# Selective-scan layer kernel: state carry moved from the scan's initial operand into the decay tile, with new C-row loads, buffer counts and slot schedule

A Trainium2 kernel in Tile, reviewed for correctness before it was run.

## The reference

~~~python
import numpy as np
import jax
import jax.numpy as jnp
def _softmax(x, axis=-1):
    return jax.nn.softmax(x, axis=axis)
def _gelu(x):
    return jax.nn.gelu(x, approximate=True)
def _silu(x):
    return jax.nn.silu(x)
def _sigmoid(x):
    return jax.nn.sigmoid(x)
def _layernorm(x, axis=-1, eps=1e-05):
    m = jnp.mean(x, axis=axis, keepdims=True)
    v = jnp.var(x, axis=axis, keepdims=True)
    return (x - m) / jnp.sqrt(v + eps)
def _scatter_add(tgt, idx, src, axis=0):
    return tgt.at[idx].add(src)
def _segment_sum(src, seg, n):
    return jax.ops.segment_sum(src, seg, n)
kernel_name = 'mk_seq_preln_d1_jaxref_r2_0b256b'
def setup_inputs(seed: int=0):
    np.random.seed(seed)
    _w = jnp.asarray
    def _L0_attn_setup():
        import jax, jax.numpy as jnp
        import numpy as np
        D_MODEL = 512
        D_STATE = 16
        DT_RANK = 64
        DT_MIN, DT_MAX = (0.001, 0.1)
        def _s6(x, A_log, D, x_proj_w, dt_proj_w, dt_proj_b):
            A = -jnp.exp(A_log)
            xp = jnp.einsum('bld,ed->ble', x, x_proj_w)
            d_rank = xp[..., :DT_RANK]
            Bm = xp[..., DT_RANK:DT_RANK + D_STATE]
            Cm = xp[..., DT_RANK + D_STATE:]
            delta = jax.nn.softplus(jnp.einsum('blr,dr->bld', d_rank, dt_proj_w) + dt_proj_b)
            deltaA = jnp.exp(jnp.einsum('bld,dn->bldn', delta, A))
            deltaB_u = jnp.einsum('bld,bln,bld->bldn', delta, Bm, x)
            def step(h, inp):
                dA_t, dBu_t, C_t = inp
                h = dA_t * h + dBu_t
                y = jnp.einsum('bdn,bn->bd', h, C_t)
                return (h, y)
            b, l, d = x.shape
            h0 = jnp.zeros((b, d, D_STATE), x.dtype)
            _, ys = jax.lax.scan(step, h0, (deltaA.transpose(1, 0, 2, 3), deltaB_u.transpose(1, 0, 2, 3), Cm.transpose(1, 0, 2)))
            y = ys.transpose(1, 0, 2) + x * D
            return y
        key = jax.random.key(seed)
        ks = jax.random.split(key, 6)
        x = jax.random.normal(ks[0], (2, 1024, D_MODEL), jnp.float32)
        A_log = jax.random.normal(ks[1], (D_MODEL, D_STATE), jnp.float32)
        D = jax.random.normal(ks[2], (D_MODEL,), jnp.float32)
        x_proj_w = jax.random.normal(ks[3], (DT_RANK + 2 * D_STATE, D_MODEL), jnp.float32) * D_MODEL ** (-0.5)
        dt_init_std = DT_RANK ** (-0.5)
        dt_proj_w = jax.random.uniform(ks[4], (D_MODEL, DT_RANK), jnp.float32, -dt_init_std, dt_init_std)
        dt = jnp.exp(jax.random.uniform(ks[5], (D_MODEL,), jnp.float32) * (np.log(DT_MAX) - np.log(DT_MIN)) + np.log(DT_MIN))
        dt_proj_b = dt + jnp.log(-jnp.expm1(-dt))
        return {'x': x, 'A_log': A_log, 'D': D, 'x_proj_w': x_proj_w, 'dt_proj_w': dt_proj_w, 'dt_proj_b': dt_proj_b}
    _L0_attn_in = _L0_attn_setup()
    def _L0_ffn_setup():
        import jax, jax.numpy as jnp
        import numpy as np
        B, S, IN, OUT = (4, 4096, 512, 512)
        EPS = 1e-06
        def _xla_quantized_matmul(x2d, weight_q, weight_scale):
            amax = jnp.max(jnp.abs(x2d), axis=-1, keepdims=True)
            x_scale = jnp.maximum(amax, EPS) / 127.0
            x_q = jnp.clip(jnp.round(x2d / x_scale), -128, 127).astype(jnp.int8)
            acc = jax.lax.dot_general(x_q, weight_q, (((1,), (1,)), ((), ())), preferred_element_type=jnp.int32)
            return acc.astype(jnp.float32) * x_scale * weight_scale[None, :]
        key = jax.random.key(seed)
        k1, k2, k3, k4 = jax.random.split(key, 4)
        x = jax.random.normal(k1, (B, S, IN), dtype=jnp.float32)
        weight_q = jax.random.randint(k2, (OUT, IN), -128, 128, dtype=jnp.int32).astype(jnp.int8)
        weight_scale = jax.random.uniform(k3, (OUT,), dtype=jnp.float32, minval=0.001, maxval=0.01)
        bias = jax.random.normal(k4, (OUT,), dtype=jnp.float32) * 0.01
        return {'x': x, 'weight_q': weight_q, 'weight_scale': weight_scale, 'bias': bias}
    _L0_ffn_in = _L0_ffn_setup()
    _d = {'L0_attn_x': _L0_attn_in['x'], 'L0_attn_A_log': _L0_attn_in['A_log'], 'L0_attn_D': _L0_attn_in['D'], 'L0_attn_x_proj_w': _L0_attn_in['x_proj_w'], 'L0_attn_dt_proj_w': _L0_attn_in['dt_proj_w'], 'L0_attn_dt_proj_b': _L0_attn_in['dt_proj_b'], 'L0_ffn_weight_q': _L0_ffn_in['weight_q'], 'L0_ffn_weight_scale': _L0_ffn_in['weight_scale'], 'L0_ffn_bias': _L0_ffn_in['bias']}
    _x0 = _d['L0_attn_x']
    _d['L0_attn_x'] = jax.random.normal(jax.random.fold_in(jax.random.key(seed), 1), (8, 2048, 512), dtype=_x0.dtype)
    del _x0
    return _d
def reference(L0_attn_x, L0_attn_A_log, L0_attn_D, L0_attn_x_proj_w, L0_attn_dt_proj_w, L0_attn_dt_proj_b, L0_ffn_weight_q, L0_ffn_weight_scale, L0_ffn_bias):
    def _L0_attn_ref(x, A_log, D, x_proj_w, dt_proj_w, dt_proj_b):
        import jax, jax.numpy as jnp
        import numpy as np
        D_MODEL = 512
        D_STATE = 16
        DT_RANK = 64
        DT_MIN, DT_MAX = (0.001, 0.1)
        def _s6(x, A_log, D, x_proj_w, dt_proj_w, dt_proj_b):
            A = -jnp.exp(A_log)
            xp = jnp.einsum('bld,ed->ble', x, x_proj_w)
            d_rank = xp[..., :DT_RANK]
            Bm = xp[..., DT_RANK:DT_RANK + D_STATE]
            Cm = xp[..., DT_RANK + D_STATE:]
            delta = jax.nn.softplus(jnp.einsum('blr,dr->bld', d_rank, dt_proj_w) + dt_proj_b)
            deltaA = jnp.exp(jnp.einsum('bld,dn->bldn', delta, A))
            deltaB_u = jnp.einsum('bld,bln,bld->bldn', delta, Bm, x)
            def step(h, inp):
                dA_t, dBu_t, C_t = inp
                h = dA_t * h + dBu_t
                y = jnp.einsum('bdn,bn->bd', h, C_t)
                return (h, y)
            b, l, d = x.shape
            h0 = jnp.zeros((b, d, D_STATE), x.dtype)
            _, ys = jax.lax.scan(step, h0, (deltaA.transpose(1, 0, 2, 3), deltaB_u.transpose(1, 0, 2, 3), Cm.transpose(1, 0, 2)))
            y = ys.transpose(1, 0, 2) + x * D
            return y
        return _s6(x, A_log, D, x_proj_w, dt_proj_w, dt_proj_b)
    def _L0_ffn_ref(x, weight_q, weight_scale, bias):
        import jax, jax.numpy as jnp
        import numpy as np
        B, S, IN, OUT = (4, 4096, 512, 512)
        EPS = 1e-06
        def _xla_quantized_matmul(x2d, weight_q, weight_scale):
            amax = jnp.max(jnp.abs(x2d), axis=-1, keepdims=True)
            x_scale = jnp.maximum(amax, EPS) / 127.0
            x_q = jnp.clip(jnp.round(x2d / x_scale), -128, 127).astype(jnp.int8)
            acc = jax.lax.dot_general(x_q, weight_q, (((1,), (1,)), ((), ())), preferred_element_type=jnp.int32)
            return acc.astype(jnp.float32) * x_scale * weight_scale[None, :]
        orig_shape = x.shape
        x2d = x.reshape(-1, orig_shape[-1])
        out = _xla_quantized_matmul(x2d, weight_q, weight_scale)
        out = out.reshape(*orig_shape[:-1], out.shape[-1])
        out = out + bias
        return out
    x = L0_attn_x
    x = x + _L0_attn_ref(_layernorm(x, axis=-1), L0_attn_A_log, L0_attn_D, L0_attn_x_proj_w, L0_attn_dt_proj_w, L0_attn_dt_proj_b)
    x = x + _L0_ffn_ref(_layernorm(x, axis=-1), L0_ffn_weight_q, L0_ffn_weight_scale, L0_ffn_bias)
    return x
_drawn_inputs = setup_inputs
def setup_inputs(seed=0):
    import zlib
    import numpy as np
    out = dict(_drawn_inputs(seed))
    spreads = {}
    factors = {'L0_ffn_bias': 62.251}
    for name, (base, spread) in spreads.items():
        noise = np.random.default_rng([zlib.crc32(name.encode()), seed]).standard_normal(out[name].shape)
        drawn = base * np.exp(spread * noise) if base else spread * noise
        out[name] = jnp.asarray(drawn.astype(out[name].dtype))
    for name, factor in factors.items():
        out[name] = (out[name] * factor).astype(out[name].dtype)
    return out
~~~

## The kernel before

This version passed the check below.

~~~python
from contextlib import ExitStack
import concourse.bass as bass
import concourse.tile as tile
from concourse import mybir
from concourse.bass import ds, ts
from concourse.masks import make_identity
from concourse._compat import with_exitstack
F32 = mybir.dt.float32
BF16 = mybir.dt.bfloat16
I8 = mybir.dt.int8
I32 = mybir.dt.int32
AF = mybir.ActivationFunctionType
ALU = mybir.AluOpType
AX = mybir.AxisListType
P = 128
HALF = 64
T = 512
LN_EPS = 1e-05
Q_EPS = 1e-06
ROUND = 12582912.0
DIAG_STATES = [1, 3, 5, 9, 10, 13]
PREP_AT = dict(
    stats=(-54, -53, -52, -50),
    aggregate=(-50, -48, -46, -45),
    rstd=-37,
    norm=(6, 6, 7, 10),
    xnt_pe=(10, 12, 13, 15),
    xnt_act=(12, 13, 15, 17),
    xp_pe=(17, 18, 21, 21),
    xp_act=24,
    bt_pe=26,
    bt_act=26,
    dt_pe=(27, 30, 31, 32),
    softplus=(27, 30, 32, 34),
    dlt_pe=(36, 38, 40, 42),
    du=(37, 39, 41, 43),
)
POST_AT = dict(
    load=(-10, 3),
    residual=(10, 13, 14, 14),
    stats=(15, 17, 19, 23),
    aggregate=(19, 22, 22, 24),
    rstd=27,
    norm=(29, 29, 29, 34),
    amax=(31, 36),
    scales=37,
    inverses=41,
    add_bias=(30, 38),
    rnd=(47, 47, 49, 49),
    q_pe=(48, 53, 59, 65),
    q_act=(51, 55, 60, 66),
    o_pe=(57, 62, 68, 71),
    o_out=(59, 64, 70, 73),
    add_x1=(65, 75),
    store=(75, 79),
    add_x=(-1, 0, 8, 10),
)
LATE_AT = dict(
    load=(-9, -4),
    residual=(10, 11, 11, 14),
    stats=(14, 18, 20, 20),
    aggregate=(18, 19, 20, 21),
    rstd=21,
    norm=(24, 25, 27, 30),
    amax=(28, 31),
    scales=32,
    inverses=34,
    add_bias=(33, 36),
    rnd=(37, 39, 39, 43),
    q_pe=(38, 41, 46, 50),
    q_act=(41, 42, 47, 51),
    o_pe=(44, 48, 52, 54),
    o_out=(46, 50, 54, 56),
    add_x1=(55, 60),
    store=(60, 64),
    add_x=(0, 1, 9, 10),
)
Y_BEHIND = 11
LAST_LOAD = (30, 56)
LAST_ADD_X = (50, 52, 61, 62)
SKIP_AT = (44, 46, 55, 57)
EXP_NONE = (6, 8, 9, 11, 12, 16, 18, 20, 28, 29, 30, 31, 32, 33, 34, 37, 45, 50, 51, 54, 56, 62)
EXP_TWO = (0, 1, 3, 4, 10, 15, 19, 22, 23, 24, 35, 36, 39, 41, 42, 43, 46, 53, 57, 58, 61, 63)
@with_exitstack
def kernel_body(
    ctx: ExitStack,
    tc: tile.TileContext,
    x: bass.AP,
    a_log: bass.AP,
    d_skip: bass.AP,
    xproj_t: bass.AP,
    dtproj_t: bass.AP,
    dt_b: bass.AP,
    wq_t: bass.AP,
    w_scale: bass.AP,
    bias: bass.AP,
    out: bass.AP,
):
    nc = tc.nc
    B, L, DM = x.shape
    N = a_log.shape[1]
    R = dtproj_t.shape[0]
    E = xproj_t.shape[1]
    OUT = w_scale.shape[0]
    ND = DM // P
    NT = T // P
    G = 4
    NG = N // G
    NPAIR = N // 2
    CPB = L // T
    NCHUNK = B * CPB
    assert OUT == T == DM
    xf = x.flatten_outer_dims().rearrange("(k c p) d -> k p c d", p=P, c=NT)
    of = out.flatten_outer_dims()
    const = ctx.enter_context(tc.tile_pool(name="const", bufs=1))
    xpool = ctx.enter_context(tc.tile_pool(name="xp", bufs=3))
    chan = ctx.enter_context(tc.tile_pool(name="chan", bufs=2))
    bcp = ctx.enter_context(tc.tile_pool(name="bc", bufs=3))
    work = ctx.enter_context(tc.tile_pool(name="work", bufs=2))
    small = ctx.enter_context(tc.tile_pool(name="small", bufs=6))
    dram = ctx.enter_context(tc.tile_pool(name="dram", bufs=2, space=bass.MemoryType.DRAM))
    diagd = ctx.enter_context(tc.tile_pool(name="diagd", bufs=1, space=bass.MemoryType.DRAM))
    ps_y = ctx.enter_context(tc.tile_pool(name="ps_y", bufs=1, space=bass.MemoryType.PSUM))
    ps_b = ctx.enter_context(tc.tile_pool(name="ps_b", bufs=3, space=bass.MemoryType.PSUM))
    ps_m = ctx.enter_context(tc.tile_pool(name="ps_m", bufs=1, space=bass.MemoryType.PSUM))
    pin = tc.keep_in_program_order
    xn = {}
    def load_x(k):
        t = xpool.tile([P, NT, DM], F32, tag="x", name=f"x_{k}")
        pin(nc.sync.dma_start(out=t, in_=xf[k]))
        xn[k] = t
    x_0 = xpool.tile([P, NT, DM], F32, tag="x", name="x_0")
    for i in range(NT):
        pin(nc.sync.dma_start(out=x_0[:, i, :], in_=xf[0][:, i, :]))
    xn[0] = x_0
    nhalf = const.tile([P, 2 * NT], F32, name="nhalf")
    pin(nc.gpsimd.memset(nhalf, -0.5))
    ident = const.tile([P, P], F32, name="ident")
    make_identity(nc, ident)
    alog_sb = const.tile([P, ND, N], F32, name="alog_sb")
    pin(nc.scalar.dma_start(out=alog_sb, in_=a_log.rearrange("(c p) n -> p c n", p=P)))
    xproj_sb = const.tile([P, ND, E], F32, name="xproj_sb")
    pin(nc.scalar.dma_start(out=xproj_sb, in_=xproj_t.rearrange("(c p) e -> p c e", p=P)))
    warm = small.tile([P, 2 * NT], F32, tag="warm", bufs=1, name="warm")
    pin(nc.scalar.activation(warm, nhalf, AF.Exp))
    dtproj_sb = const.tile([P, DM], F32, name="dtproj_sb")
    pin(nc.gpsimd.memset(dtproj_sb, 0.0))
    pin(nc.sync.dma_start(out=dtproj_sb[:R], in_=dtproj_t))
    xp = const.tile([P, T], F32, name="xp")
    pin(nc.gpsimd.memset(xp, 0.0))
    dtb_sb = const.tile([P, ND], F32, name="dtb_sb")
    pin(nc.sync.dma_start(out=dtb_sb, in_=dt_b.rearrange("(c p) -> p c", p=P)))
    dsk_sb = const.tile([P, ND], F32, name="dsk_sb")
    pin(nc.sync.dma_start(out=dsk_sb, in_=d_skip.rearrange("(c p) -> p c", p=P)))
    for k in range(1, min(3, NCHUNK)):
        load_x(k)
    wq_i32 = work.tile([P, ND, OUT // 4], I32, tag="hc", bufs=3, name="wq_i32")
    pin(nc.sync.dma_start(out=wq_i32, in_=wq_t.rearrange("(c p) o -> p c o", p=P)))
    zeros = work.tile([P, T], F32, tag="hc", bufs=3, name="zeros")
    pin(nc.vector.memset(zeros, 0.0))
    a_exp = const.tile([P, ND, N], F32, name="a_exp")
    pin(nc.scalar.activation(a_exp, alog_sb, AF.Exp))
    a_neg = const.tile([P, ND, N], F32, name="a_neg")
    diag_d = const.tile([P, ND, P], F32, name="diag_d")
    wq_sb = const.tile([P, ND, OUT], BF16, name="wq_sb")
    ws_b = const.tile([P, OUT], F32, name="ws_b")
    bias_b = const.tile([P, OUT], F32, name="bias_b")
    state = [const.tile([P, ND], F32, name=f"state_{n}") for n in range(N)]
    DIAG = DIAG_STATES
    dg_dram = [diagd.tile([len(DIAG), P, NT, P], F32, name=f"dg_{j}") for j in range(2)]
    def is_diag(k, n):
        return n in DIAG or (k == 0 and n == 0)
    def zero_diagonals(j):
        for i in range(len(DIAG)):
            pin(nc.sync.dma_start(out=dg_dram[j][i], in_=zeros.rearrange("p (i t) -> p i t", t=P)))
    def late_constants():
        pin(nc.vector.tensor_scalar(a_neg, a_exp, -1.0, None, ALU.mult))
    def gpsimd_constants():
        for d in range(ND):
            pin(
                nc.gpsimd.tensor_scalar(
                    diag_d[:, d, :], ident, dsk_sb[:, d : d + 1], None, ALU.mult
                )
            )
        pin(nc.gpsimd.tensor_copy(wq_sb, wq_i32.bitcast(I8)))
    SLOTS = N * ND
    xn_t, delta, b_t = {}, {}, {}
    cts, bcs = {}, {}
    sts = {}
    mvs, nmrs, rstds, x1, zs, qts = {}, {}, {}, {}, {}, {}
    das, pbs, bts, hs, hcs, ys = {}, {}, {}, {}, {}, {}
    def stats(key, i, src):
        if key not in mvs:
            mvs[key] = small.tile([P, 2 * NT, 2], F32, tag="mv", bufs=2, name=f"mv_{key}")
        st = small.tile([P, 6], F32, tag="st", name=f"st_{key}_{i}")
        pin(nc.vector.bn_stats(st, src))
        sts[key, i] = st
    def aggregate(key, i):
        pin(nc.vector.bn_aggr(mvs[key][:, i, :], sts.pop((key, i))))
    def rstd_of(key, first, n):
        mv = mvs.pop(key)[:, ds(first, n), :]
        ve = small.tile([P, n], F32, tag="ve", name=f"ve_{key}")
        pin(nc.gpsimd.tensor_scalar(ve, mv[:, :, 1], LN_EPS, None, ALU.add))
        rstd = small.tile([P, n], F32, tag="rstd", name=f"rstd_{key}")
        pin(nc.gpsimd.tensor_tensor(rstd, ve, nhalf[:, :n], ALU.pow))
        nm = small.tile([P, n], F32, tag="nm", name=f"nm_{key}")
        pin(nc.gpsimd.tensor_scalar(nm, mv[:, :, 0], -1.0, None, ALU.mult))
        nmr = small.tile([P, n], F32, tag="nmr", name=f"nmr_{key}")
        pin(nc.gpsimd.tensor_tensor(nmr, nm, rstd, ALU.mult))
        for i in range(n):
            nmrs[key, first + i], rstds[key, first + i] = nmr[:, i : i + 1], rstd[:, i : i + 1]
    def store_diagonals(k):
        dg = dg_dram[k % 2]
        for j, n in enumerate(DIAG):
            pin(
                nc.sync.dma_start(
                    out=bass.AP(
                        tensor=dg.tensor,
                        offset=dg.offset + j * P * NT * P,
                        ap=[[NT * P + 1, P], [P, NT]],
                    ),
                    in_=b_t[k][:, :, n],
                )
            )
    def misc(name):
        return ps_m.tile([P, T], F32, tag="ps", name=name)
    def prep(k):
        key = k - 2
        st = {}
        def norm(i):
            pin(
                nc.scalar.activation(
                    xn[k][:, i, :],
                    xn[k][:, i, :],
                    AF.Identity,
                    bias=nmrs.pop((key, NT + i)),
                    scale=rstds.pop((key, NT + i)),
                )
            )
        def xnt_pe(d):
            pt = misc(f"pxn_{k}_{d}")
            for i in range(NT):
                pin(nc.tensor.transpose(pt[:, ts(i, P)], xn[k][:, i, ts(d, P)], ident))
            st["pt", d] = pt
        def xnt_act(d):
            if d == 0:
                xn_t[k] = chan.tile([P, ND, T], F32, tag="xnT", name=f"xnT_{k}")
            pin(nc.scalar.copy(xn_t[k][:, d, :], st.pop(("pt", d))))
        def xp_pe(d):
            if d == 0:
                st["pp"] = misc(f"pxp_{k}")
            pin(
                nc.tensor.matmul(
                    st["pp"][:E],
                    lhsT=xproj_sb[:, d, :],
                    rhs=xn_t[k][:, d, :],
                    start=(d == 0),
                    stop=(d == ND - 1),
                )
            )
        def xp_act():
            pin(nc.scalar.copy(xp[:E], st.pop("pp")[:E]))
            bc = dram.tile([N, T], F32, tag="bc", name=f"bc_{k}")
            pin(nc.sync.dma_start(out=bc, in_=xp[R + N : E]))
            bcs[k] = bc
        def bt_pe():
            pt = misc(f"pbt_{k}")
            for i in range(NT):
                pin(
                    nc.tensor.transpose(
                        pt[:, ds(i * E, E)], xp[:E, ts(i, P)], ident[:E, :E]
                    )
                )
            st["pbt"] = pt
        def bt_act():
            t = chan.tile([P, NT, N], F32, tag="BT", name=f"BT_{k}")
            pin(
                nc.scalar.copy(
                    t, st.pop("pbt")[:, : NT * E].rearrange("p (i e) -> p i e", e=E)[:, :, R : R + N]
                )
            )
            b_t[k] = t
            store_diagonals(k)
        def dt_pe(d):
            pd = misc(f"pdt_{k}_{d}")
            pin(
                nc.tensor.matmul(
                    pd, lhsT=dtproj_sb[:, ts(d, P)], rhs=xp, start=True, stop=True
                )
            )
            st["pd", d] = pd
        def softplus(d):
            if d == 0:
                delta[k] = chan.tile([P, ND, T], F32, tag="delta", name=f"delta_{k}")
            pin(
                nc.scalar.activation(
                    delta[k][:, d, :], st.pop(("pd", d)), AF.Softplus, bias=dtb_sb[:, d : d + 1]
                )
            )
        def dlt_pe(i):
            pt = misc(f"pdl_{k}_{i}")
            for d in range(ND):
                pin(nc.tensor.transpose(pt[:, ts(d, P)], delta[k][:, d, ts(i, P)], ident))
            st["pdl", i] = pt
        def du(i):
            t = xn[k][:, i, :]
            pin(nc.vector.tensor_tensor(t, st.pop(("pdl", i)), t, ALU.mult))
        at = PREP_AT
        each = dict(
            stats=lambda i: stats(key, NT + i, xn[k][:, i, :]),
            aggregate=lambda i: aggregate(key, NT + i),
            norm=norm,
            xnt_pe=xnt_pe,
            xnt_act=xnt_act,
            xp_pe=xp_pe,
            dt_pe=dt_pe,
            softplus=softplus,
            dlt_pe=dlt_pe,
            du=du,
        )
        once = dict(xp_act=xp_act, bt_pe=bt_pe, bt_act=bt_act)
        if k in (1, 2):
            once["rstd"] = lambda: rstd_of(key, NT, NT)
        steps = []
        for name, step in each.items():
            for i, slot in enumerate(at[name]):
                steps.append((slot, lambda step=step, i=i: step(i)))
        for name, step in once.items():
            steps.append((at[name], step))
        return sorted(steps, key=lambda at: at[0])
    def prep_first(second):
        x = xn[0]
        mv = small.tile([P, NT, 2], F32, tag=f"mv{NT}", name="mv_0")
        ve = small.tile([P, NT], F32, tag="ve", name="ve_0")
        rstd = small.tile([P, NT], F32, tag="rstd", name="rstd_0")
        nmr = small.tile([P, NT], F32, tag="nmr", name="nmr_0")
        xnt = chan.tile([P, ND, T], F32, tag="xnT", name="xnT_0")
        xn_t[0] = xnt
        dl = chan.tile([P, ND, T], F32, tag="delta", name="delta_0")
        delta[0] = dl
        bt = chan.tile([P, NT, N], F32, tag="BT", name="BT_0")
        b_t[0] = bt
        pts, pps = {}, {}
        def measure(i):
            st = small.tile([P, 6], F32, tag="st", name=f"st_0_{i}")
            pin(nc.vector.bn_stats(st, x[:, i, :]))
            pin(nc.vector.bn_aggr(mv[:, i, :], st))
            one = slice(i, i + 1)
            pin(nc.vector.tensor_scalar(ve[:, one], mv[:, i, 1:2], LN_EPS, None, ALU.add))
            pin(nc.gpsimd.tensor_tensor(rstd[:, one], ve[:, one], nhalf[:, one], ALU.pow))
        def norm(i):
            one = slice(i, i + 1)
            pin(
                nc.vector.tensor_scalar(
                    nmr[:, one], mv[:, i, 0:1], -1.0, rstd[:, one], ALU.mult, ALU.mult
                )
            )
            pin(
                nc.scalar.activation(
                    x[:, i, :], x[:, i, :], AF.Identity, bias=nmr[:, one], scale=rstd[:, one]
                )
            )
        def turn(i):
            pt = ps_b.tile([P, T], F32, tag="b", name=f"pxn_0_{i}")
            for d in range(ND):
                pin(nc.tensor.transpose(pt[:, ts(d, P)], x[:, i, ts(d, P)], ident))
            pts[i] = pt
        def turned(i):
            pin(
                nc.scalar.copy(
                    xnt[:, :, ts(i, P)], pts.pop(i).rearrange("p (d t) -> p d t", t=P)
                )
            )
        def project(i):
            pp = misc(f"pxp_0_{i}")
            for d in range(ND):
                pin(
                    nc.tensor.matmul(
                        pp[:E, :P],
                        lhsT=xproj_sb[:, d, :],
                        rhs=xnt[:, d, ts(i, P)],
                        start=(d == 0),
                        stop=(d == ND - 1),
                    )
                )
            pin(nc.vector.tensor_copy(xp[:E, ts(i, P)], pp[:E, :P]))
        def dt(i):
            for d in range(ND):
                if i == 0:
                    if d % 2 == 0:
                        pdt = ps_y.tile([P, 2, T], F32, tag=f"y{d // 2}", name=f"pdt_0_{d // 2}")
                    pps[d] = pdt[:, d % 2, :]
                pin(
                    nc.tensor.matmul(
                        pps[d][:, ts(i, P)],
                        lhsT=dtproj_sb[:, ts(d, P)],
                        rhs=xp[:, ts(i, P)],
                        start=True,
                        stop=True,
                    )
                )
        pw = misc("pwarm")
        for _ in range(9):
            pin(nc.tensor.matmul(pw[:, :P], lhsT=ident, rhs=ident, start=True, stop=True))
        measure(0)
        measure(1)
        norm(0)
        turn(0)
        measure(2)
        norm(1)
        turn(1)
        turned(0)
        measure(3)
        norm(2)
        turn(2)
        turned(1)
        late_constants()
        norm(3)
        project(0)
        turn(3)
        turned(2)
        turned(3)
        pin(nc.scalar.activation(warm, nhalf, AF.Softplus))
        for step in second[:1]:
            step()
        project(1)
        dt(0)
        for step in second[1:2]:
            step()
        project(2)
        dt(1)
        for step in second[2:3]:
            step()
        project(3)
        bc = dram.tile([N, T], F32, tag="bc", name="bc_0")
        pin(nc.sync.dma_start(out=bc, in_=xp[R + N : E]))
        bcs[0] = bc
        pbt = ps_b.tile([P, T], F32, tag="b", name="pbt_0")
        for i in range(NT):
            pin(nc.tensor.transpose(pbt[:, ds(i * E, E)], xp[:E, ts(i, P)], ident[:E, :E]))
        pin(
            nc.vector.tensor_copy(
                bt, pbt[:, : NT * E].rearrange("p (i e) -> p i e", e=E)[:, :, R : R + N]
            )
        )
        dt(2)
        dt(3)
        load_c(0)
        for s in range(2):
            bts[s] = work.tile([P, NT, P], F32, tag="dg", bufs=2, name=f"dg_0_{s}")
            for i in range(NT):
                pin(
                    nc.gpsimd.tensor_scalar(
                        bts[s][:, i, :], ident, bt[:, i, s : s + 1], None, ALU.mult
                    )
                )
        for d in range(ND):
            pin(
                nc.scalar.activation(
                    dl[:, d, :], pps[d], AF.Softplus, bias=dtb_sb[:, d : d + 1]
                )
            )
            pt = ps_b.tile([P, T], F32, tag="b", name=f"pdl_0_{d}")
            for i in range(NT):
                pin(nc.tensor.transpose(pt[:, ts(i, P)], dl[:, d, ts(i, P)], ident))
            t = x[:, :, ts(d, P)]
            pin(nc.vector.tensor_tensor(t, pt.rearrange("p (i d) -> p i d", d=P), t, ALU.mult))
        b_pe(0)
        b_pe(1)
        plan(0, [(1, step) for step in second[3:]])
        gpsimd_constants()
        zero_diagonals(0)
        store_diagonals(0)
        pin(nc.sync.dma_start(out=ws_b, in_=w_scale.partition_broadcast(P)))
        pin(nc.sync.dma_start(out=bias_b, in_=bias.partition_broadcast(P)))
        zero_diagonals(1)
    def add_x(k, i):
        t = split(x1[k, i // 2][:, i % 2, :])
        for half in range(2):
            pin(
                nc.tensor.matmul(
                    ys[k, i // 2][:, half, i % 2, :, :],
                    lhsT=ident,
                    rhs=t[:, :, half, :],
                    start=False,
                    stop=False,
                    skip_group_check=True,
                )
            )
    def split(t):
        return t.rearrange("p (d h c) -> p d h c", h=2, c=HALF)
    def post(k):
        key = k + 1
        st = {}
        def load(j):
            t = work.tile([P, 2, DM], F32, tag="x1", bufs=3, name=f"x1_{k}_{j}")
            pin(nc.sync.dma_start(out=t, in_=xf[k][:, ds(2 * j, 2), :]))
            x1[k, j] = t
        def x1_of(i):
            return x1[k, i // 2][:, i % 2, :]
        def residual(i):
            pin(nc.scalar.copy(split(x1_of(i)), y_of(k, i)))
        def norm(i):
            if i == 0:
                zs[k] = work.tile([P, NT, DM], F32, tag="z", bufs=1, name=f"z_{k}")
            pin(
                nc.scalar.activation(
                    zs[k][:, i, :],
                    x1_of(i),
                    AF.Identity,
                    bias=nmrs.pop((key, i)),
                    scale=rstds.pop((key, i)),
                )
            )
        def add_bias(j):
            t = x1[k, j]
            b = bias_b.unsqueeze(1).to_broadcast([P, 2, OUT])
            pin(nc.gpsimd.tensor_tensor(t, t, b, ALU.add))
        def amax(j):
            if j == 0:
                st["am"] = small.tile([P, NT], F32, tag="am", name=f"am_{k}")
            two = slice(2 * j, 2 * j + 2)
            pin(
                nc.vector.tensor_reduce(
                    st["am"][:, two], zs[k][:, two, :], AX.X, ALU.max, apply_absolute_value=True
                )
            )
        def scales():
            xs = small.tile([P, NT], F32, tag="xs", name=f"xs_{k}")
            pin(nc.gpsimd.tensor_scalar(xs, st["am"], Q_EPS, 1.0 / 127.0, ALU.max, ALU.mult))
            st["xs"] = xs
        def inverses():
            rs = small.tile([P, NT], F32, tag="rs", name=f"rs_{k}")
            pin(nc.vector.reciprocal(rs, st["xs"]))
            st["rs"] = rs
        def rnd(i):
            z = zs[k][:, i, :]
            pin(nc.scalar.activation(z, z, AF.Copy, bias=ROUND, scale=st["rs"][:, i : i + 1]))
        def q_pe(i):
            pz = misc(f"pz_{k}_{i}")
            for d in range(ND):
                pin(nc.tensor.transpose(pz[:, ts(d, P)], zs[k][:, i, ts(d, P)], ident))
            st["pz", i] = pz
        def q_act(i):
            qt = work.tile([P, ND, P], BF16, tag="qT", name=f"qT_{k}_{i}")
            pin(
                nc.scalar.activation(
                    qt, st.pop(("pz", i)).rearrange("p (d t) -> p d t", t=P), AF.Copy, bias=-ROUND
                )
            )
            qts[i] = qt
        def o_pe(i):
            po = misc(f"po_{k}_{i}")
            qt = qts.pop(i)
            for d in range(ND):
                pin(
                    nc.tensor.matmul(
                        po, lhsT=qt[:, d, :], rhs=wq_sb[:, d, :], start=(d == 0), stop=(d == ND - 1)
                    )
                )
            st["po", i] = po
        def o_out(i):
            pin(
                nc.vector.scalar_tensor_tensor(
                    zs[k][:, i, :],
                    st.pop(("po", i)),
                    st["xs"][:, i : i + 1],
                    ws_b,
                    ALU.mult,
                    ALU.mult,
                )
            )
        def add_x1(j):
            o = zs[k][:, ds(2 * j, 2), :]
            pin(nc.gpsimd.tensor_tensor(o, o, x1.pop((k, j)), ALU.add))
        def store(j):
            pin(
                nc.sync.dma_start(
                    out=of[ds(k * T + 2 * j * P, 2 * P), :].rearrange("(c p) d -> p c d", p=P),
                    in_=zs[k][:, ds(2 * j, 2), :],
                )
            )
        at = POST_AT if k < NCHUNK - 2 else LATE_AT
        each = dict(
            add_x=lambda i: add_x(k, i),
            residual=residual,
            stats=lambda i: stats(key, i, x1_of(i)),
            aggregate=lambda i: aggregate(key, i),
            norm=norm,
            rnd=rnd,
            q_pe=q_pe,
            q_act=q_act,
            o_pe=o_pe,
            o_out=o_out,
        )
        pair = dict(load=load, amax=amax, add_bias=add_bias, add_x1=add_x1, store=store)
        n = 2 * NT if k + 3 < NCHUNK else NT
        once = dict(rstd=lambda: rstd_of(key, 0, n), scales=scales, inverses=inverses)
        steps = []
        for name, step in (each | pair).items():
            for i, slot in enumerate(at[name]):
                steps.append((slot, lambda step=step, i=i: step(i)))
        for name, step in once.items():
            steps.append((at[name], step))
        return sorted(steps, key=lambda at: at[0])
    LAST = NCHUNK * N
    def exp_unit(u):
        s, d = divmod(u, ND)
        if s >= LAST:
            return
        k, n = divmod(s, N)
        t = work.tile([P, T], F32, tag="da", bufs=10, name=f"da_{k}_{n}_{d}")
        pin(nc.scalar.activation(t, delta[k][:, d, :], AF.Exp, scale=a_neg[:, d, n : n + 1]))
        das[u] = t
    def bt_piece(s, i):
        if s >= LAST:
            return
        k, n = divmod(s, N)
        if is_diag(k, n):
            if i == 0:
                bts[s] = work.tile([P, NT, P], F32, tag="dg", bufs=2, name=f"dg_{k}_{n}")
                pin(nc.sync.dma_start(out=bts[s], in_=dg_dram[k % 2][DIAG.index(n)]))
            return
        if i == 0:
            bts[s] = work.tile([P, NT, DM], F32, tag="bT", bufs=3, name=f"bT_{k}_{n}")
        pin(
            nc.scalar.activation(
                bts[s][:, i, :], xn[k][:, i, :], AF.Copy, scale=b_t[k][:, i, n : n + 1]
            )
        )
    def b_pe(u):
        s, d = divmod(u, ND)
        if s >= LAST:
            return
        k, n = divmod(s, N)
        pb = ps_b.tile([P, T], F32, tag="b", name=f"pb_{k}_{n}_{d}")
        for i in range(NT):
            if is_diag(k, n):
                pin(
                    nc.tensor.matmul(
                        pb[:, ts(i, P)],
                        lhsT=xn[k][:, i, ts(d, P)],
                        rhs=bts[s][:, i, :],
                        start=True,
                        stop=True,
                    )
                )
            else:
                pin(nc.tensor.transpose(pb[:, ts(i, P)], bts[s][:, i, ts(d, P)], ident))
        pbs[u] = pb
    def scan(u):
        s, d = divmod(u, ND)
        k, n = divmod(s, N)
        if d == 0:
            hs[s] = work.tile([P, ND, T], F32, tag="h", bufs=3, name=f"h_{k}_{n}")
        pin(
            nc.vector.tensor_tensor_scan(
                hs[s][:, d, :],
                das.pop(u),
                pbs.pop(u),
                0.0 if k % CPB == 0 else state[n][:, d : d + 1],
                ALU.mult,
                ALU.add,
            )
        )
    def load_c(s):
        if s >= LAST:
            return
        k, n = divmod(s, N)
        t = bcp.tile([P, 2, T], F32, tag="c", name=f"c_{k}_{n}")
        pin(nc.sync.dma_start(out=t, in_=bcs[k][ds(n, 2), :].partition_broadcast(P)))
        cts[s // 2] = t
    def c_mult(s):
        if s < 0 or s >= LAST - 1:
            return
        k, n = divmod(s, N)
        h = hs.pop(s)
        if k % CPB != CPB - 1:
            pin(nc.gpsimd.tensor_copy(state[n], h[:, :, T - 1]))
        hc = work.tile([P, ND, T], F32, tag="hc", bufs=3, name=f"hc_{k}_{n}")
        c = cts[s // 2][:, n % 2, :]
        pin(nc.gpsimd.tensor_tensor(hc, h, c.unsqueeze(1).to_broadcast([P, ND, T]), ALU.mult))
        hcs[s] = hc
    def y_pe(s):
        if s < 0 or s >= LAST - 1:
            return
        k, n = divmod(s, N)
        for i in range(NT):
            if n == 0 and i % 2 == 0:
                ys[k, i // 2] = ps_y.tile(
                    [P, 2, 2, ND, HALF], F32, tag=f"y{i // 2}", name=f"y_{k}_{i // 2}"
                )
            for d in range(ND):
                y_halves(k, i, d, hcs[s], first=(n == 0 and i % 2 == 0 and d == 0))
    def y_halves(k, i, d, hc, first=False, last=False):
        for half in range(2):
            rows = ds(half * HALF, HALF)
            pin(
                nc.tensor.matmul(
                    ys[k, i // 2][:, half, i % 2, d, :],
                    lhsT=hc[rows, d, ts(i, P)],
                    rhs=ident[rows, rows],
                    is_transpose=True,
                    start=first,
                    stop=last,
                    skip_group_check=True,
                )
            )
    def y_of(k, i):
        return ys[k, i // 2][:, :, i % 2, :, :].rearrange("p h d c -> p d h c")
    def skip_pe(k, i):
        for d in range(ND):
            for half in range(2):
                rows = ds(half * HALF, HALF)
                pin(
                    nc.tensor.matmul(
                        ys[k, i // 2][:, half, i % 2, d, :],
                        lhsT=xn_t[k][rows, d, ts(i, P)],
                        rhs=diag_d[rows, d, rows],
                        start=False,
                        stop=False,
                        skip_group_check=True,
                    )
                )
    def finish():
        k, s = NCHUNK - 1, LAST - 1
        h = hs.pop(s)
        hc = work.tile([P, ND, T], F32, tag="hc", bufs=3, name=f"hc_{k}_{N - 1}")
        c = cts[s // 2][:, (N - 1) % 2, :]
        for d in range(ND):
            pin(nc.vector.tensor_tensor(hc[:, d, :], h[:, d, :], c, ALU.mult))
            for i in range(NT):
                y_halves(k, i, d, hc, last=(d == ND - 1))
        mv = small.tile([P, NT, 2], F32, tag=f"mv{NT}", name="mv_last")
        am = small.tile([P, NT], F32, tag="am", name="am_last")
        xs = small.tile([P, NT], F32, tag="xs", name="xs_last")
        rs = small.tile([P, NT], F32, tag="rs", name="rs_last")
        ve = small.tile([P, NT], F32, tag="ve", name="ve_last")
        rstd = small.tile([P, NT], F32, tag="rstd", name="rstd_last")
        nmr = small.tile([P, NT], F32, tag="nmr", name="nmr_last")
        z_all = work.tile([P, NT, DM], F32, tag="z", bufs=1, name="z_last")
        st = {}
        def x1_of(i):
            return x1[k, i // 2][:, i % 2, :]
        def measure(i):
            one = slice(i, i + 1)
            t = x1_of(i)
            pin(nc.scalar.copy(split(t), y_of(k, i)))
            six = small.tile([P, 6], F32, tag="st", name=f"st_last_{i}")
            pin(nc.vector.bn_stats(six, t))
            pin(nc.vector.bn_aggr(mv[:, i, :], six))
            pin(nc.vector.tensor_scalar(ve[:, one], mv[:, i, 1:2], LN_EPS, None, ALU.add))
            pin(nc.gpsimd.tensor_tensor(rstd[:, one], ve[:, one], nhalf[:, one], ALU.pow))
        def norm(i):
            one = slice(i, i + 1)
            pin(
                nc.vector.tensor_scalar(
                    nmr[:, one], mv[:, i, 0:1], -1.0, rstd[:, one], ALU.mult, ALU.mult
                )
            )
            pin(
                nc.scalar.activation(
                    z_all[:, i, :], x1_of(i), AF.Identity, bias=nmr[:, one], scale=rstd[:, one]
                )
            )
        def quantise(i):
            one = slice(i, i + 1)
            z = z_all[:, i, :]
            pin(
                nc.vector.tensor_reduce(
                    am[:, one], z, AX.X, ALU.max, apply_absolute_value=True
                )
            )
            pin(
                nc.vector.tensor_scalar(
                    xs[:, one], am[:, one], Q_EPS, 1.0 / 127.0, ALU.max, ALU.mult
                )
            )
            pin(nc.vector.reciprocal(rs[:, one], xs[:, one]))
            pin(nc.scalar.activation(z, z, AF.Copy, bias=ROUND, scale=rs[:, one]))
            pin(nc.gpsimd.tensor_tensor(x1_of(i), x1_of(i), bias_b, ALU.add))
            pz = ps_b.tile([P, T], F32, tag="b", name=f"pz_last_{i}")
            for d in range(ND):
                pin(nc.tensor.transpose(pz[:, ts(d, P)], z[:, ts(d, P)], ident))
            qt = work.tile([P, ND, P], BF16, tag="qT", name=f"qT_last_{i}")
            pin(
                nc.scalar.activation(
                    qt, pz.rearrange("p (d t) -> p d t", t=P), AF.Copy, bias=-ROUND
                )
            )
            if i % 2 == 0:
                st["po"] = ps_y.tile([P, 2, T], F32, tag=f"y{i // 2}", name=f"po_last_{i // 2}")
            po = st["po"][:, i % 2, :]
            for d in range(ND):
                pin(
                    nc.tensor.matmul(
                        po, lhsT=qt[:, d, :], rhs=wq_sb[:, d, :], start=(d == 0), stop=(d == ND - 1)
                    )
                )
            return po
        def output(i, po):
            o = z_all[:, i, :]
            pin(
                nc.vector.scalar_tensor_tensor(
                    o, po, xs[:, i : i + 1], ws_b, ALU.mult, ALU.mult
                )
            )
            adder = nc.vector if i == NT - 1 else nc.gpsimd
            pin(adder.tensor_tensor(o, o, x1_of(i), ALU.add))
            pin(nc.sync.dma_start(out=of[ds(k * T + i * P, P), :], in_=o))
        pos = {}
        measure(0)
        measure(1)
        norm(0)
        measure(2)
        norm(1)
        pos[0] = quantise(0)
        measure(3)
        norm(2)
        pos[1] = quantise(1)
        norm(3)
        pos[2] = quantise(2)
        output(0, pos[0])
        pos[3] = quantise(3)
        for i in range(1, NT):
            output(i, pos[i])
    todo = [[] for _ in range((NCHUNK + 2) * SLOTS)]
    def plan(first, steps):
        for slot, step in steps:
            todo[first + slot].append(step)
    prep_of = [prep(k) for k in range(NCHUNK)]
    prep_first([step for slot, step in prep_of[1] if slot < 0] if NCHUNK > 1 else [])
    ahead = 7
    for u in range(ahead):
        exp_unit(u)
    for k in range(NCHUNK):
        plan(k * SLOTS, [(SKIP_AT[i], lambda k=k, i=i: skip_pe(k, i)) for i in range(NT)])
        if k < NCHUNK - 1:
            plan((k + 1) * SLOTS, post(k))
        if k + 1 < NCHUNK:
            plan(k * SLOTS, [at for at in prep_of[k + 1] if at[0] >= 0 or k > 0])
    for u in range(NCHUNK * SLOTS + Y_BEHIND):
        k, slot = divmod(u, SLOTS)
        s, d = divmod(u, ND)
        if d == 0:
            c_mult(s - 1)
            if s % 2 == 0:
                load_c(s + 2)
        for _ in range(0 if slot in EXP_NONE else 2 if slot in EXP_TWO else 1):
            exp_unit(ahead)
            ahead += 1
        if k < NCHUNK:
            bt_piece(s + 2, d)
            b_pe(u + 2)
            scan(u)
        if (u - Y_BEHIND) % ND == 0 and u >= Y_BEHIND:
            sy = (u - Y_BEHIND) // ND
            if sy % N == 1:
                y_pe(sy - 1)
            if sy % N:
                y_pe(sy)
        for step in todo[u]:
            step()
        if slot == 2 and 0 < k < NCHUNK - 2:
            load_x(k + 2)
        if k == NCHUNK - 1 and slot in LAST_LOAD:
            j = LAST_LOAD.index(slot)
            t = work.tile([P, 2, DM], F32, tag="x1", bufs=3, name=f"x1_{k}_{j}")
            pin(nc.sync.dma_start(out=t, in_=xf[k][:, ds(2 * j, 2), :]))
            x1[k, j] = t
        if k == NCHUNK - 1 and slot in LAST_ADD_X:
            add_x(k, LAST_ADD_X.index(slot))
    finish()
_OUT = "out_0_dram"
def kernel(
    L0_attn_x,
    L0_attn_A_log,
    L0_attn_D,
    L0_attn_x_proj_w,
    L0_attn_dt_proj_w,
    L0_attn_dt_proj_b,
    L0_ffn_weight_q,
    L0_ffn_weight_scale,
    L0_ffn_bias,
):
    import numpy as _np
    import concourse.bacc as _bacc
    from concourse.bass_utils import run_bass_kernel_spmd as _run
    given = {
        "x": _np.asarray(L0_attn_x),
        "a_log": _np.asarray(L0_attn_A_log),
        "d_skip": _np.asarray(L0_attn_D),
        "xproj_t": _np.asarray(L0_attn_x_proj_w).T,
        "dtproj_t": _np.asarray(L0_attn_dt_proj_w).T,
        "dt_b": _np.asarray(L0_attn_dt_proj_b),
        "wq_t": _np.ascontiguousarray(_np.asarray(L0_ffn_weight_q).T).view(_np.int32),
        "w_scale": _np.asarray(L0_ffn_weight_scale),
        "bias": _np.asarray(L0_ffn_bias),
    }
    nc = _bacc.Bacc("TRN2", target_bir_lowering=False, num_devices=1)
    arrays, args = {}, []
    for name, a in given.items():
        a = _np.ascontiguousarray(a)
        arrays[f"in_{name}_dram"] = a
        args.append(
            nc.dram_tensor(
                f"in_{name}_dram", a.shape, mybir.dt.from_np(a.dtype), kind="ExternalInput"
            ).ap()
        )
    shape = given["x"].shape
    args.append(nc.dram_tensor(_OUT, shape, F32, kind="ExternalOutput").ap())
    with tile.TileContext(nc) as tc:
        kernel_body(tc, *args)
    r = _run(nc, [arrays], core_ids=[0])
    return r.results[0][_OUT]
~~~

## The change

The state carried between chunks is folded into the first column of the decay tile. A small per-chunk table `first_a` holds exp(A·delta) of the chunk's first token, GpSimd multiplies it by `state[n]` into `das[s][:, :, 0]`, and the scan starts from the constant 1.0. ScalarE keeps the last state, C rows are loaded one state at a time, and decay tiles become one [P, ND, T] tile per state with three buffers. The slot tables for normalisation, projection, quantisation and the exponentials are retuned, and a few small buffers are trimmed to make room.

~~~diff
--- before.py
+++ after.py
@@ -19,42 +19,44 @@
 Q_EPS = 1e-06
 ROUND = 12582912.0
 DIAG_STATES = [1, 3, 5, 9, 10, 13]
 PREP_AT = dict(
-    stats=(-54, -53, -52, -50),
-    aggregate=(-50, -48, -46, -45),
+    stats=(-53, -53, -50, -48),
+    aggregate=(-49, -49, -44, -39),
     rstd=-37,
-    norm=(6, 6, 7, 10),
-    xnt_pe=(10, 12, 13, 15),
-    xnt_act=(12, 13, 15, 17),
-    xp_pe=(17, 18, 21, 21),
-    xp_act=24,
+    norm=(3, 4, 7, 7),
+    xnt_pe=(9, 11, 14, 15),
+    xnt_act=(11, 13, 15, 17),
+    xp_pe=(17, 17, 21, 24),
+    xp_act=25,
     bt_pe=26,
     bt_act=26,
     dt_pe=(27, 30, 31, 32),
-    softplus=(27, 30, 32, 34),
-    dlt_pe=(36, 38, 40, 42),
-    du=(37, 39, 41, 43),
+    softplus=(27, 31, 32, 34),
+    carry_mul=36,
+    carry_exp=44,
+    dlt_pe=(35, 37, 39, 41),
+    du=(37, 38, 41, 43),
 )
 POST_AT = dict(
-    load=(-10, 3),
-    residual=(10, 13, 14, 14),
-    stats=(15, 17, 19, 23),
-    aggregate=(19, 22, 22, 24),
+    load=(-9, 3),
+    residual=(12, 12, 13, 14),
+    stats=(14, 16, 18, 24),
+    aggregate=(20, 23, 27, 27),
     rstd=27,
-    norm=(29, 29, 29, 34),
-    amax=(31, 36),
-    scales=37,
-    inverses=41,
-    add_bias=(30, 38),
-    rnd=(47, 47, 49, 49),
-    q_pe=(48, 53, 59, 65),
-    q_act=(51, 55, 60, 66),
+    norm=(29, 29, 32, 34),
+    amax=(33, 35),
+    scales=38,
+    inverses=39,
+    add_bias=(30, 45),
+    rnd=(46, 46, 48, 49),
+    q_pe=(49, 53, 59, 63),
+    q_act=(51, 54, 60, 64),
     o_pe=(57, 62, 68, 71),
     o_out=(59, 64, 70, 73),
-    add_x1=(65, 75),
-    store=(75, 79),
-    add_x=(-1, 0, 8, 10),
+    add_x1=(64, 73),
+    store=(73, 78),
+    add_x=(-3, 0, 10, 10),
 )
 LATE_AT = dict(
     load=(-9, -4),
     residual=(10, 11, 11, 14),
@@ -74,14 +76,15 @@
     add_x1=(55, 60),
     store=(60, 64),
     add_x=(0, 1, 9, 10),
 )
+KEEP = 2
 Y_BEHIND = 11
 LAST_LOAD = (30, 56)
 LAST_ADD_X = (50, 52, 61, 62)
-SKIP_AT = (44, 46, 55, 57)
-EXP_NONE = (6, 8, 9, 11, 12, 16, 18, 20, 28, 29, 30, 31, 32, 33, 34, 37, 45, 50, 51, 54, 56, 62)
-EXP_TWO = (0, 1, 3, 4, 10, 15, 19, 22, 23, 24, 35, 36, 39, 41, 42, 43, 46, 53, 57, 58, 61, 63)
+SKIP_AT = (43, 46, 55, 60)
+EXP_NONE = (2, 4, 6, 8, 9, 11, 14, 16, 20, 28, 29, 30, 31, 32, 33, 34, 46, 48, 49, 50, 54, 56)
+EXP_TWO = (0, 1, 3, 5, 7, 17, 18, 22, 23, 25, 35, 38, 41, 47, 51, 53, 55, 57, 59, 61, 62, 63)
 @with_exitstack
 def kernel_body(
     ctx: ExitStack,
     tc: tile.TileContext,
@@ -114,11 +117,11 @@
     of = out.flatten_outer_dims()
     const = ctx.enter_context(tc.tile_pool(name="const", bufs=1))
     xpool = ctx.enter_context(tc.tile_pool(name="xp", bufs=3))
     chan = ctx.enter_context(tc.tile_pool(name="chan", bufs=2))
-    bcp = ctx.enter_context(tc.tile_pool(name="bc", bufs=3))
+    bcp = ctx.enter_context(tc.tile_pool(name="bc", bufs=5))
     work = ctx.enter_context(tc.tile_pool(name="work", bufs=2))
-    small = ctx.enter_context(tc.tile_pool(name="small", bufs=6))
+    small = ctx.enter_context(tc.tile_pool(name="small", bufs=5))
     dram = ctx.enter_context(tc.tile_pool(name="dram", bufs=2, space=bass.MemoryType.DRAM))
     diagd = ctx.enter_context(tc.tile_pool(name="diagd", bufs=1, space=bass.MemoryType.DRAM))
     ps_y = ctx.enter_context(tc.tile_pool(name="ps_y", bufs=1, space=bass.MemoryType.PSUM))
     ps_b = ctx.enter_context(tc.tile_pool(name="ps_b", bufs=3, space=bass.MemoryType.PSUM))
@@ -157,16 +160,17 @@
     wq_i32 = work.tile([P, ND, OUT // 4], I32, tag="hc", bufs=3, name="wq_i32")
     pin(nc.sync.dma_start(out=wq_i32, in_=wq_t.rearrange("(c p) o -> p c o", p=P)))
     zeros = work.tile([P, T], F32, tag="hc", bufs=3, name="zeros")
     pin(nc.vector.memset(zeros, 0.0))
-    a_exp = const.tile([P, ND, N], F32, name="a_exp")
+    a_exp = alog_sb
     pin(nc.scalar.activation(a_exp, alog_sb, AF.Exp))
     a_neg = const.tile([P, ND, N], F32, name="a_neg")
     diag_d = const.tile([P, ND, P], F32, name="diag_d")
     wq_sb = const.tile([P, ND, OUT], BF16, name="wq_sb")
     ws_b = const.tile([P, OUT], F32, name="ws_b")
     bias_b = const.tile([P, OUT], F32, name="bias_b")
     state = [const.tile([P, ND], F32, name=f"state_{n}") for n in range(N)]
+    first_a = {}
     DIAG = DIAG_STATES
     dg_dram = [diagd.tile([len(DIAG), P, NT, P], F32, name=f"dg_{j}") for j in range(2)]
     def is_diag(k, n):
         return n in DIAG or (k == 0 and n == 0)
@@ -304,8 +308,20 @@
             st["pdl", i] = pt
         def du(i):
             t = xn[k][:, i, :]
             pin(nc.vector.tensor_tensor(t, st.pop(("pdl", i)), t, ALU.mult))
+        def carry_mul():
+            first_a[k] = small.tile([P, N, ND], F32, tag="first_a", bufs=2, name=f"first_a_{k}")
+            pin(
+                nc.gpsimd.tensor_tensor(
+                    first_a[k],
+                    a_neg.rearrange("p d n -> p n d"),
+                    delta[k][:, :, 0].unsqueeze(1).to_broadcast([P, N, ND]),
+                    ALU.mult,
+                )
+            )
+        def carry_exp():
+            pin(nc.scalar.activation(first_a[k], first_a[k], AF.Exp))
         at = PREP_AT
         each = dict(
             stats=lambda i: stats(key, NT + i, xn[k][:, i, :]),
             aggregate=lambda i: aggregate(key, NT + i),
@@ -318,8 +334,10 @@
             dlt_pe=dlt_pe,
             du=du,
         )
         once = dict(xp_act=xp_act, bt_pe=bt_pe, bt_act=bt_act)
+        if k % CPB != 0:
+            once["carry_mul"], once["carry_exp"] = carry_mul, carry_exp
         if k in (1, 2):
             once["rstd"] = lambda: rstd_of(key, NT, NT)
         steps = []
         for name, step in each.items():
@@ -444,9 +462,10 @@
             )
         )
         dt(2)
         dt(3)
-        load_c(0)
+        for s in range(3):
+            load_c(s)
         for s in range(2):
             bts[s] = work.tile([P, NT, P], F32, tag="dg", bufs=2, name=f"dg_0_{s}")
             for i in range(NT):
                 pin(
@@ -608,11 +627,23 @@
         s, d = divmod(u, ND)
         if s >= LAST:
             return
         k, n = divmod(s, N)
-        t = work.tile([P, T], F32, tag="da", bufs=10, name=f"da_{k}_{n}_{d}")
-        pin(nc.scalar.activation(t, delta[k][:, d, :], AF.Exp, scale=a_neg[:, d, n : n + 1]))
-        das[u] = t
+        own = slice(0 if k % CPB == 0 else 1, T)
+        pin(
+            nc.scalar.activation(
+                das[s][:, d, own], delta[k][:, d, own], AF.Exp, scale=a_neg[:, d, n : n + 1]
+            )
+        )
+    def carry(s):
+        if s >= LAST:
+            return
+        k, n = divmod(s, N)
+        das[s] = work.tile([P, ND, T], F32, tag="da", bufs=3, name=f"da_{k}_{n}")
+        if k % CPB != 0:
+            pin(
+                nc.gpsimd.tensor_tensor(das[s][:, :, 0], first_a[k][:, n, :], state[n], ALU.mult)
+            )
     def bt_piece(s, i):
         if s >= LAST:
             return
         k, n = divmod(s, N)
@@ -655,33 +686,38 @@
             hs[s] = work.tile([P, ND, T], F32, tag="h", bufs=3, name=f"h_{k}_{n}")
         pin(
             nc.vector.tensor_tensor_scan(
                 hs[s][:, d, :],
-                das.pop(u),
+                das[s][:, d, :],
                 pbs.pop(u),
-                0.0 if k % CPB == 0 else state[n][:, d : d + 1],
+                0.0 if k % CPB == 0 else 1.0,
                 ALU.mult,
                 ALU.add,
             )
         )
     def load_c(s):
         if s >= LAST:
             return
         k, n = divmod(s, N)
-        t = bcp.tile([P, 2, T], F32, tag="c", name=f"c_{k}_{n}")
-        pin(nc.sync.dma_start(out=t, in_=bcs[k][ds(n, 2), :].partition_broadcast(P)))
-        cts[s // 2] = t
+        t = bcp.tile([P, T], F32, tag="c", name=f"c_{k}_{n}")
+        pin(nc.sync.dma_start(out=t, in_=bcs[k][n, :].partition_broadcast(P)))
+        cts[s] = t
     def c_mult(s):
+        if s < 0 or s >= LAST - 1:
+            return
+        k, n = divmod(s, N)
+        h = hs[s]
+        hc = work.tile([P, ND, T], F32, tag="hc", bufs=3, name=f"hc_{k}_{n}")
+        c = cts.pop(s)
+        pin(nc.gpsimd.tensor_tensor(hc, h, c.unsqueeze(1).to_broadcast([P, ND, T]), ALU.mult))
+        hcs[s] = hc
+    def keep_state(s):
         if s < 0 or s >= LAST - 1:
             return
         k, n = divmod(s, N)
         h = hs.pop(s)
         if k % CPB != CPB - 1:
-            pin(nc.gpsimd.tensor_copy(state[n], h[:, :, T - 1]))
-        hc = work.tile([P, ND, T], F32, tag="hc", bufs=3, name=f"hc_{k}_{n}")
-        c = cts[s // 2][:, n % 2, :]
-        pin(nc.gpsimd.tensor_tensor(hc, h, c.unsqueeze(1).to_broadcast([P, ND, T]), ALU.mult))
-        hcs[s] = hc
+            pin(nc.scalar.copy(state[n], h[:, :, T - 1]))
     def y_pe(s):
         if s < 0 or s >= LAST - 1:
             return
         k, n = divmod(s, N)
@@ -725,9 +761,9 @@
     def finish():
         k, s = NCHUNK - 1, LAST - 1
         h = hs.pop(s)
         hc = work.tile([P, ND, T], F32, tag="hc", bufs=3, name=f"hc_{k}_{N - 1}")
-        c = cts[s // 2][:, (N - 1) % 2, :]
+        c = cts.pop(s)
         for d in range(ND):
             pin(nc.vector.tensor_tensor(hc[:, d, :], h[:, d, :], c, ALU.mult))
             for i in range(NT):
                 y_halves(k, i, d, hc, last=(d == ND - 1))
@@ -830,26 +866,34 @@
             todo[first + slot].append(step)
     prep_of = [prep(k) for k in range(NCHUNK)]
     prep_first([step for slot, step in prep_of[1] if slot < 0] if NCHUNK > 1 else [])
     ahead = 7
+    for s in range(2):
+        carry(s)
     for u in range(ahead):
         exp_unit(u)
     for k in range(NCHUNK):
         plan(k * SLOTS, [(SKIP_AT[i], lambda k=k, i=i: skip_pe(k, i)) for i in range(NT)])
         if k < NCHUNK - 1:
             plan((k + 1) * SLOTS, post(k))
         if k + 1 < NCHUNK:
             plan(k * SLOTS, [at for at in prep_of[k + 1] if at[0] >= 0 or k > 0])
+    want = 0
     for u in range(NCHUNK * SLOTS + Y_BEHIND):
         k, slot = divmod(u, SLOTS)
         s, d = divmod(u, ND)
+        if d == KEEP:
+            keep_state(s - 1)
         if d == 0:
+            carry(s + 2)
             c_mult(s - 1)
-            if s % 2 == 0:
-                load_c(s + 2)
-        for _ in range(0 if slot in EXP_NONE else 2 if slot in EXP_TWO else 1):
+        if d == 2:
+            load_c(s + 3)
+        want += 0 if slot in EXP_NONE else 2 if slot in EXP_TWO else 1
+        while want and slot not in EXP_NONE and ahead < (s + 3) * ND:
             exp_unit(ahead)
             ahead += 1
+            want -= 1
         if k < NCHUNK:
             bt_piece(s + 2, d)
             b_pe(u + 2)
             scan(u)
~~~

## The check

The check is the build for the chip, then a run in the instruction-level simulator with its race detector on. The run must end, and the outputs must be finite and agree with the reference within bounds. The ways it can end:

A. it passes
B. a data race: two accesses to the same memory (SBUF, PSUM or DRAM) that nothing orders, a PSUM bank conflict among them
C. a semaphore race: a wait that different increments can meet, or an increment or clear that is not ordered with a wait and can change what the wait sees
D. deadlock or hang: instructions wait on each other for ever, whether the build finds the cycle, the simulator stops, or the run times out
E. NaN or inf turns up in an output or on the way
F. wrong values: finite, but they differ from the reference by more than the check allows
G. a read of memory that was never written or still holds another tile's data, or an access out of bounds
H. the build refuses the kernel: no space, an operand or instruction that the hardware rules do not allow, or a check of the builder such as low-precision accumulation
I. the chip stops the program with an error

## The review, before the run

**Recurrence.** With initial 1.0, the first scan element is `da[0]*1 + b[0]`, and `da[0]` is exp(A·delta0)·state. That is the same recurrence as before. When `k % CPB == 0`, `own` starts at 0 and the initial value is 0.0. Otherwise `carry` writes column 0 and `exp_unit` writes columns 1 to 511, so no column stays unwritten.

**first_a.** All four softplus steps finish by slot 34. `carry_mul` is at 36, `carry_exp` at 44, and the first `carry` of the next chunk at 56. The last reader is at slot 52 of its own chunk, so two tiles overlap and `bufs=2` suffices.

**state[n].** `keep_state` writes at s+1, and `carry` for the next chunk reads at s+14. `keep_state` runs at d==2 and pops `hs` after `c_mult` has used it at d==0. `finish` still owns LAST-1.

**Exponential lead.** Each table has 22 entries, so a chunk issues 64. Starting at 7 with the cap `(s + 3) * ND`, the count of issued units is:
- 12 at slots 3 and 4;
- 16 at slots 7 to 9;
- 36 through slots 28 to 34, where the scan needs 35;
- 52 through slot 50, where it needs 51;
- 71 at slot 63, which is 64+7 with `want` back at 0.

No scan precedes its exponential. The cap also guarantees that `das[s+2]` exists.

**da slots (3).** Tile s+3 is first written after scan (s,3) in code order. Leaving a `k % CPB == 0` chunk, `carry(16)` at slot 56 writes before unit 60 first writes `das[15]` at slot 57. The allocation order becomes 14, 16, 15. The slots needed were freed by scans 51 and 55, so nothing waits on itself. GpSimd and ScalarE write disjoint columns, and the scan reads both; the framework tracks both edges and the slot release.

**C rows.** `load_c(s+3)` at d==2 leaves four live tiles against five buffers. `bcs[k+1]` is written at slot 25 and first read at slot 54.

**small, bufs=5.** The `st` tag is tightest. Prep statistics fall at chunk slots 11, 11, 14, 16 and are aggregated at 15, 15, 20, 25. Post statistics fall at 14, 16, 18, 24 and are aggregated at 20, 23, 27, 27. The peak is five at slot 18, exactly the count. At slot 27 the aggregates precede `rstd` because the sort is stable.

**Single PSUM slot `ps`.** `q_pe(3)` at 63 now precedes `o_out(1)` at 64, which reads the previous tile in that slot. PE waits for VectorE. Before `o_out(1)`, VectorE only needs scan 64, whose `b_pe(64)` was emitted at slot 62 and whose exponential at slot 60. There is no cycle. The other inversions (`xnt`, `dt`, `dlt`, `q_pe(2)`) fall within one slot, a pattern the old version already had. At slot 9, `o_out(3)` is planned before `xnt_pe(0)`.

**x1, z, qT, y.** `add_x1(0)` frees an x1 slot at chunk slot 0, before the load at slot 3. Residuals end at slot 14 and the next y tile begins at 15. Each `qT` reuse follows its `o_pe`.

**In-place `a_exp = alog_sb`.** It has one ScalarE write and one later VectorE reader, and nothing else reads the raw values.

**Space, the place deserving least trust.** Per partition:
- const: about 17504 bytes
- x: 24576
- chan: 33280
- c: 10240
- work: 124928
- small: about 2112

The total is about 212640. The Trainium skill's SBUF page leaves about 208 KiB usable, about 212,800. It fits with roughly 200 bytes spare, and the `a_exp` alias and smaller `small` pool provide that margin. Any hidden constants must fit in it.

**Numerics.** The product is rounded before the exponential instead of inside the activation's affine step, for one column only, which is negligible.

Chances: A 88%, B 2%, C 1%, D 3%, E 0.5%, F 2%, G 1%, H 2%, I 0.5%.

Forecast: A

## The result

The version passed the check. It also gave the right result on a Trainium2 chip.

## Which parts matter

Each of these was run through the same check:

- the change without its part at lines 81 to 161 (from `SKIP_AT = (44, 46, 55, 57)`) of the kernel before: passed the check

## Why

The carry rewrite is algebraically the same recurrence. For a chunk with `k % CPB != 0`, `carry` writes `first_a[k][:, n, :] * state[n]` into `das[s][:, :, 0]`. The scan then starts from `1.0`, so its first element is that product plus the input term. The `own` slice makes `exp_unit` begin at column 1 there and at column 0 otherwise, so every column has exactly one writer. Starting `own` at 0 in every chunk would have overwritten the carried column with a plain decay. Keeping `state[n]` as the initial value would have applied the state twice.

The operands are ready in time. `softplus` ends at slot 34, `carry_mul` is at 36 and `carry_exp` at 44. The first `carry` of the next chunk is emitted at slot 56. `keep_state(s - 1)` runs at `d == KEEP`, after `c_mult(s - 1)` at `d == 0`, and it, not `c_mult`, now pops `hs[s - 1]` (`finish` pops the last one). Popping in `c_mult`, as before, would leave `keep_state` with no tile.

The exponential lead shrinks to one spare unit. It is 36 issued units through slot 34, where `scan(34)` needs 35, and 52 through slot 50, where `scan(50)` needs 51. The condition `ahead < (s + 3) * ND` matters as much as the table. At slot 3 the count is 11 and two units are wanted, but unit 12 belongs to state 3, whose `das` entry is created by `carry(s + 2)` at slot 4. Without the condition the lookup `das[s]` would fail while the kernel is built (not run).

The decay slots do not lock. `carry(16)` writes at slot 56, before unit 60 first writes `das[15]` at slot 57. The two slots they take belong to states 12 and 13, whose scans end at slots 51 and 55, earlier in code order.

In the single `ps` slot, `q_pe(3)` at slot 63 comes before `o_out(1)` at slot 64 in code order, and it waits for that read. VectorE reaches `o_out(1)` after `scan(64)`. The input of that scan comes from `b_pe(64)` at slot 62 and its decay from slot 60, so nothing VectorE needs stands behind `q_pe(3)` on TensorE. Had `b_pe` run no units ahead, its work for unit 64 would have fallen behind the waiting transpose and closed a cycle (not run).

In the small pool, the `st` tag peaks at five live tiles at slot 18, equal to `bufs=5`.

The run with a part left out restores the old `SKIP_AT`, `EXP_NONE` and `EXP_TWO`, the C pool at 3, the small pool at 6 and a separate `a_exp`. It passed. So the carry rewrite needs neither the new exponential tables nor five C buffers. With three, `load_c(3)` at slot 2 simply waits for `c_mult(0)` at slot 4, whose scans need nothing queued behind that load.

That run does not test the SBUF margin: it adds small buffers and a separate `a_exp` but saves 4096 bytes per partition of C rows. The full change built, so it fits, but the review's figure of about 200 spare bytes is arithmetic, not a tool message. Nothing above measures speed or isolates the other slot tables.

## On a chip

The result states that this version also gave the right result on a Trainium2 chip, so correctness there is shown for that run. Timing, and whether rarer interleavings of the engines stay ordered on silicon, are shown by nothing here.

## The review in hindsight

The forecast was right. The deciding steps were the substitution "With initial 1.0, the first scan element is `da[0]*1 + b[0]`", the slot-by-slot count of issued exponentials, and the check that PE waiting for `o_out(1)` has nothing VectorE needs behind it. The allocation order "14, 16, 15" was also found and closed against the scans that free the slots.

One point was argued more narrowly than the code requires. "`load_c(s+3)` at d==2 leaves four live tiles against five buffers" shows that no load waits for a reader emitted after it, but safety only needs the wait to end. The run with the old three-buffer C pool passed, which shows that a smaller pool is legal too. Naming SBUF space as the least trusted place was reasonable; the build accepted it, and the exact margin stays unconfirmed. The altered exponential tables were not checked against the `LATE_AT` steps, which one `post` uses near the end, though the result shows no harm.

## What to carry to other kernels

When a recurrence's carried value moves from an initial operand into the data, check that every column has one writer in each case of the branch and that the initial value becomes neutral. When work is issued ahead from slot tables, count issued units against needed units at every slot, and check that any cap matches the place where the tile is created. When a single-slot buffer's next writer comes before its last reader in code order, list what the reader's engine must finish first and confirm that none of it, nor anything it waits for on other engines, is queued behind the waiting writer.
